# A change to a kernel

A Trainium2 kernel in raw Bass. Each change is traced through the code before it is run; then its result is given, and at the end why.

## The inputs

From the reference program:

~~~python
kernel_name = 'mk_metaformer_d2_conv_nchw384_r4_8709e0'
~~~

The reference program's inputs, by name, type and shape:

~~~text
x: float32 [4, 96, 56, 56]
L0_conv_w_v: float32 [96, 1, 3, 3]
L0_conv_b_v: float32 [96]
L0_conv_w_q: float32 [96, 1, 3, 3]
L0_conv_b_q: float32 [96]
L0_conv_w_k: float32 [96, 1, 3, 3]
L0_conv_b_k: float32 [96]
L0_conv_w_off1: float32 [96, 1, 3, 3]
L0_conv_b_off1: float32 [96]
L0_conv_ln_g: float32 [96]
L0_conv_ln_b: float32 [96]
L0_conv_w_off2: float32 [2, 96]
L0_conv_w_out: float32 [96, 96]
L0_ffn_gate_w: float32 [96, 4]
L0_ffn_gate_b: float32 [4]
L0_ffn_w1: float32 [4, 96, 384]
L0_ffn_b1: float32 [4, 384]
L0_ffn_w2: float32 [4, 384, 96]
L0_ffn_b2: float32 [4, 96]
L1_conv_w77: float32 [96, 1, 7, 7]
L1_conv_b77: float32 [96]
L1_conv_w53: float32 [96, 1, 5, 3]
L1_conv_b53: float32 [96]
L1_conv_w35: float32 [96, 1, 3, 5]
L1_conv_b35: float32 [96]
L1_conv_w7w: float32 [96, 1, 1, 7]
L1_conv_w7h: float32 [96, 1, 7, 1]
L1_conv_w5w: float32 [96, 1, 1, 5]
L1_conv_w5h: float32 [96, 1, 5, 1]
L1_ffn_gate_w: float32 [96, 4]
L1_ffn_gate_b: float32 [4]
L1_ffn_w1: float32 [4, 96, 384]
L1_ffn_b1: float32 [4, 384]
L1_ffn_w2: float32 [4, 384, 96]
L1_ffn_b2: float32 [4, 96]
~~~

## The kernel

This version passes the check below. Parts that the changes do not touch are left out, as marked.

~~~python
import math
from collections import namedtuple
from contextlib import ExitStack
import concourse.bass as bass
from concourse import mybir
F32 = mybir.dt.float32
F32R = mybir.dt.float32r
I32 = mybir.dt.int32
U32 = mybir.dt.uint32
ALU = mybir.AluOpType
ACT = mybir.ActivationFunctionType
AX_X = mybir.AxisListType.X
NB, C, SIDE = 4, 96, 56
# ... lines 14 to 18 left out
SUB = 2 * SIDE
NSUB = 4
TILE = NSUB * SUB
TILES = PIX // TILE
# ... lines 23 to 25 left out
G = 3
Q = 4
QPIX = PIX // Q
QROWS = SIDE // Q
QPTS = POINTS // Q
# ... lines 31 to 33 left out
YCOL = QPIX // 2
PAD_A, PAD_C = 1, 3
ROWS_A = QROWS + 2 * PAD_A
CG = 6
CGROUPS = C // CG
# ... lines 39 to 41 left out
K_IN, K_OUT = CG * BAND, CG * QROWS
XCOLS = BANDS * SIDE
# ... lines 44 to 49 left out
HID_RING, H_BANKS, Y_BANKS = 4, 2, 2
XRING = 8
CEN = 3
# ... lines 53 to 59 left out
ATTN_SLOT = {2: 0, 3: 2}
CONV_SLOT = [1, 3, 4, 5]
# ... lines 62 to 69 stand in the diff
              12: [(1, 0)], 13: [(1, 1)], 14: [(1, 2)]}
LEAD_Y = {(11, 5): 0, (11, 6): 1, (11, 7): 2, (11, 9): 3, (12, 0): 4, (12, 3): 5, (12, 7): 6, (12, 9): 7}
LEAD_ADD = {(11, "combine1"): (0, 1), (11, "combine2"): (2,), (11, "combine3"): (3,), (12, "normalize0"): (4,),
            (12, "combine1"): (5,), (12, "combine2"): (6,), (12, "combine3"): (7,)}
ON_PE = {0: ("off", "query", "key", "query"), 1: ("off", "key")}
TAPS_OF = {"value": 0, "key": 1, "off": 2, "query": 3}
STEPS = [(-1, p) for p in range(LEAD)] + [(slot, p) for slot in range(SLOTS) for p in range(TILES)]
Job = namedtuple("Job", "n place kind image tile norm step")
JOBS, PLACED = {}, []
for _slot, _p in STEPS:
    if _slot < 0 or (_slot, _p) in START_JOBS:
        _todo = [what and (what[0][0], int(what[0][1]), what[1]) for what in START_JOBS.get((_slot, _p), [])]
    elif _p <= 2:
        _todo = [(*NORM_SLOT[_slot], 2 * _p + i) for i in (1, 2)] if _slot in NORM_SLOT else []
    elif _p <= 5:
# ... lines 85 to 89 left out
    for _place, (_kind, _image, _tile) in [(i, what) for i, what in enumerate(_todo) if what]:
        _job = Job(len(PLACED), _place, "f" if _kind == "f" else "c", _image, _tile,
                   None if _kind == "f" else (_kind, _image), (_slot, _p))
# ... lines 93 to 98 stand in the diff
    LATE[_step] = [job for job in JOBS[STEPS[_i - 1]] if job.place == 1] if _i > 0 else []
DIRECT = (0, 2, 3)
# ... lines 101 to 109 left out
def attn_stages(slot, p):
# ... lines 111 to 114 left out
    for b, first in ATTN_SLOT.items():
        if slot == first and p >= 3:
            return [(b, p - 3)]
        if slot == first + 1 and p < 3:
            return [(b, p + 4)]
    return []
def conv_chunk(slot, p, c):
    for b, first in enumerate(CONV_SLOT):
        i = ((slot - first) * TILES + p - FILL_STEP) * CHUNKS + c - FILL_CHUNK
# ... lines 124 to 126 left out
def metaformer_kernel(nc, a, out):
    with ExitStack() as ctx:
        def sb(name, shape, dt=F32):
            return ctx.enter_context(nc.sbuf_tensor(name, shape, dt))
        def bank(name):
            return ctx.enter_context(nc.psum_tensor(name, [128, 512], F32))
        def sem(name):
            return ctx.enter_context(nc.semaphore(name))
        def scratch(name, shape):
            return nc.dram_tensor(name, shape, F32, kind="Internal").ap()
# ... lines 137 to 139 left out
        x_in = a["x"].rearrange("b c h w -> b c (h w)")
# ... lines 141 to 151 left out
        ident = sb("ident", [128, 128])
        q_mask = sb("q_mask", [128, Q])
# ... lines 154 to 164 left out
        w_out = sb("w_out", [C, C])
# ... lines 166 to 173 left out
        w_exp = sb("w_exp", [128, G, Q * C])
# ... lines 175 to 187 left out
        w_a, b_a, w_c, w53, w35, w7, w5, b_c = views(all_w)
# ... lines 189 to 202 left out
        hidden = [sb(f"hidden{i}", [128, TILE]) for i in range(HID_RING - 1)]
        hidden3_at = nc.sbuf_base
        hidden.append(sb("hidden3", [128, TILE]))
        w_out_q = hidden[0][0:C, 0:C * Q]
        gate_t = [sb(f"gate_t{i}", [128, 2, TILE]) for i in range(2)]
        part = sb("part", [C, E, TILE])
        pair = sb("pair", [128, 2, TILE])
# ... lines 210 to 214 left out
        parts = [slice(first * NSUB, last * NSUB) for first, last in GATE_TILES]
# ... lines 216 to 226 left out
        vq_mem = sb("vq_mem", [128, 2 * G * QPIX])
        value = vq_mem[:, 0:G * QPIX].rearrange("p (g n) -> p g n", g=G)
        query = vq_mem[:, G * QPIX:2 * G * QPIX].rearrange("p (g n) -> p g n", g=G)
        kon_mem = sb("kon_mem", [128, 2 * G * QPTS + 4 * 2 * G * 128])
        key = kon_mem[:, 0:G * QPTS].rearrange("p (g n) -> p g n", g=G)
        off = kon_mem[:, G * QPTS:2 * G * QPTS].rearrange("p (g n) -> p g n", g=G)
# ... lines 233 to 256 left out
        res_mem = sb("res_mem", [128, CGROUPS * XCOLS])
        x_res = res_mem[0:C, 0:PIX]
        acc = [m[0:K_OUT, 0:CGROUPS * XCOLS].rearrange("p (g n) -> p g n", g=CGROUPS) for m in (vq_mem, res_mem)]
# ... lines 260 to 265 stand in the diff
                                 (pair[:, :, :].rearrange("p i n -> p (i n)"), 7), (hidden[1], 3), (hidden[2], 3)),
                "key": in_blocks((w2[1][:, :, :].rearrange("p j d -> p (j d)"), 9), (toep_own, 18)),
                "query": in_blocks((res_mem, 27))}
        def over(name, shape, dt, at):
            return nc.alloc_sbuf_tensor_at(name, shape, dt, offset=-(-at // 32) * 32)
        w2h = over("w2h", [128, CHUNKS, C], F32R, m2_at)
        w2l = over("w2l", [128, CHUNKS, C], F32R, w_exp_at)
        in_w2 = over("in_w2", [128, 5, TILE], F32R, w2_0_at)
        in_hidden = over("in_hidden", [128, TILE], F32R, hidden3_at)
        in_w1 = over("in_w1", [128, TILE], F32, w1h0_at)
        hid_ring = [hidden[0], hidden[1], hidden[2], in_w1]
        hi_ring = [in_w2[:, 0, :], in_w2[:, 1, :], in_w2[:, 2, :], w1h0_mem[:, TILE:2 * TILE]]
        lo_ring = [in_w2[:, 3, :], in_w2[:, 4, :], in_hidden[:, :], w1h0_mem[:, 2 * TILE:3 * TILE]]
# ... lines 279 to 285 left out
        y_ps = [bank(f"y_ps{i}") for i in range(Y_BANKS)]
        lt_ps, lb_ps, lg_ps, at_ps = bank("lt_ps"), bank("lb_ps"), bank("lg_ps"), bank("at_ps")
# ... lines 288 to 293 stand in the diff
        w_out_ld = sem("w_out_ld")
        small_ld = sem("small_ld")
        taps_spread = sem("taps_spread")
        taps_set = sem("taps_set")
# ... lines 298 to 303 left out
        wexp_ps = sem("wexp_ps")
        w_out_spread = sem("w_out_spread")
        wexp_done = sem("wexp_done")
# ... lines 307 to 337 left out
        g_moved = sem("g_moved")
        gates_st = [[sem(f"gates_st{u}_{i}") for i in range(2)] for u in range(SLOTS)]
# ... lines 340 to 346 stand in the diff
        at_free = sem("at_free")
        o_step = sem("o_step")
# ... lines 349 to 361 left out
        A_PARTS = [("value",), ("value", "query")] + [("value", "off", "key", "query")] * (NB - 2)
# ... lines 363 to 368 left out
        for b, names in ON_PE.items():
# ... lines 370 to 376 stand in the diff
        AT_VAL = [2 if b in ON_PE else 0 for b in range(NB)]
# ... lines 378 to 383 left out
        AT = {user: sum(at_size[kind] for kind, _ in at_order[:i]) for i, user in enumerate(at_order)}
# ... lines 385 to 389 left out
        APPLY, BACK, MOVE, SCORES = 6, 7, 8, 9
# ... lines 391 to 402 stand in the diff
        QUARTER_TILES = [2, 4, 6, 7]
        XQ_LOADS = [sum(Q + (image in DIRECT) for image in range(b + 1)) for b in range(NB)]
        LAST_ROW = PIX // TILE * TILE // SIDE - (Q - 1) * QROWS - TILE // SIDE + PAD_A
# ... lines 406 to 412 left out
        def norm_stores(norm, parity, tiles=TILES):
            return 16 * sum(job.norm == norm and not direct(job) and job.n % 2 == parity and job.tile < tiles for job in PLACED)
        first_f = next(job.n for job in PLACED if job.kind == "f")
# ... lines 416 to 420 left out
            return job.norm is not None and job.norm[0] == "a" and job.norm[1] in DIRECT and job.tile == TILES - 1
# ... lines 422 to 428 stand in the diff
            u, m = (slot, p - 1) if p > 0 else (slot - 1, TILES - 1)
# ... lines 430 to 434 left out
        def ring(tau):
            return slice(tau % XRING * TILE, tau % XRING * TILE + TILE)
        def tile_cols(m):
            return slice(m * TILE, (m + 1) * TILE)
        def spare(b, i):
            return 2 if b == 0 or b == 1 and i < AT_KEY else 0
        def at_bank(b, i):
            return (at_ps, *y_ps)[i % 3] if spare(b, i) else at_ps
# ... lines 443 to 451 left out
        def _(sp):
            sp.dma_start(ident[:, :], a["c_ident"]).then_inc(ident_ld, 16)
            def zero_pads(k):
                sp.wait_ge(pool_set, 2)
                n = pad[k] * SIDE
                for edge in range(2):
                    if k == "a":
                        dst = norm[k][:, :, edge * (n + PIX):edge * (n + PIX) + n].rearrange("b c n -> c b n")
                    else:
                        rows = slice(edge * (PAD_C + SIDE), edge * (PAD_C + SIDE) + PAD_C)
                        dst = norm[k][:, rows].rearrange("b y c x -> b (y c x)").rearrange("b (c n) -> c b n", c=C)
                    sp.dma_start(dst, zeros[0:C, 0:n].unsqueeze(1).broadcast_to([C, NB, n])).then_inc(pads_done[k], 16)
            def const(dst, src):
                sp.dma_start(dst, src).then_inc(const_ld, 16)
# ... lines 466 to 482 left out
            def load_tap_rows():
# ... lines 484 to 494 stand in the diff
                    src = ln_src[k][b]
                    if k == "c":
                        sp.wait_ge(ffn_st[SLOT[0, b]], 16 * (job.tile + 1))
                else:
                    u = job.image
                    src = ffn_src[u]
                    l, b = FFN[u]
                    if l == 0:
                        for q in range(job.tile * TILE // QPIX, -(-(job.tile + 1) * TILE // QPIX)):
                            sp.wait_ge(attn_st[q], 16 * (b + 1))
                    else:
                        sp.wait_ge(conv_st[b], 16 * CG * PARTS)
                sp.dma_start(ln_x[n % 2][:, :], src[:, tile_cols(job.tile)]).then_inc(ln_loaded[n % 2], 16)
            def store_norm(job):
                if job.kind == "c":
                    k, b = job.norm
                    at = job.tile * TILE + pad[k] * SIDE
                    sp.wait_ge(ln_moved, job.n + 1)
                    if direct(job):
                        for g in range(G):
                            sp.dma_start(xq[Q - 1::Q, g, LAST_ROW * SIDE:LAST_ROW * SIDE + TILE],
                                         ln_cm[job.n % 2][32 * g:32 * g + 32, :]).then_inc(xq_direct, 16)
                        return
                    if k == "a":
                        dst, src = norm[k][b][:, at:at + TILE], ln_cm[job.n % 2][:, :]
                    else:
                        dst = norm[k][b][at // SIDE:(at + TILE) // SIDE].rearrange("y c x -> c y x")
                        src = ln_cm[job.n % 2][:, :].rearrange("c (y x) -> c y x", x=SIDE)
                    sp.dma_start(dst, src).then_inc(norm_st[k, b, job.n % 2], 16)
# ... lines 524 to 558 left out
            def load_res(u, m):
                sp.wait_ge(summed, 3 * (TILES * u + m))
                sp.dma_start(res[:, :], ffn_src[u][:, tile_cols(m)]).then_inc(res_ld, 16)
            def store_ffn(u, m):
                sp.wait_ge(summed, 3 * (TILES * u + m + 1))
                sp.dma_start(ffn_dst[u][:, tile_cols(m)], ffn_out[:, :]).then_inc(ffn_st[u], 16)
# ... lines 565 to 588 left out
            def load_taps():
                sp.wait_ge(wc_done, 1)
                with nc.allow_non_contiguous_dma("small"):
# ... lines 592 to 597 left out
                    for i in range(CG):
                        sp.dma_start(bias_c[i * QROWS:(i + 1) * QROWS, :],
                                     bc_dram.rearrange("(c g) -> c g", c=CG)[i:i + 1].broadcast_to([QROWS, CGROUPS]))\
# ... lines 601 to 608 left out
                        "(q j p) c -> j p q c", q=Q, p=SUB)[j], v_tok[:, :, j, :]).then_inc(values_st, 16)
            def store_attn(b, q):
# ... lines 611 to 619 stand in the diff
                jobs = {job.place: job for job in JOBS[slot, p]}
                coming = {job.place: job for job in JOBS.get(after, [])}
                conv = CONV_SLOT.index(slot) if slot in CONV_SLOT else None
                lagging = tile_before(slot, p) if u is not None else None
                if u is not None and p == 0:
                    load_gates(u, 0, 0)
                    if lagging is None:
                        load_gates(u, 0, 1)
# ... lines 628 to 634 stand in the diff
                    load_quarter(0, 1)
                if 0 in stages and slot >= 0:
# ... lines 637 to 651 left out
                if any(stage == (5 if b in ON_PE else 4) for stage, b in stages.items()):
# ... lines 653 to 656 left out
                    if b == 1:
                        for job in PLACED:
                            if from_attn(job):
# ... lines 660 to 662 left out
                    sp.dma_start(x_res[:, :], x_in[b]).then_inc(xres_ld, 16)
# ... lines 664 to 666 left out
                    load_res(u, p)
                if u is not None and p < TILES - 1:
# ... lines 669 to 675 stand in the diff
                        store_values(stages[2], j)
                if 0 in jobs:
# ... lines 678 to 682 left out
                if slot >= 0 and 1 in coming:
                    load_norm(coming[1].n)
                if 2 in stages:
                    for j in range(3, VBLK):
# ... lines 687 to 697 stand in the diff
                    with nc.allow_non_contiguous_dma("small"):
                        sp.dma_start(ref_pos[:, :], a["c_ref_pos"]).then_inc(small_ld, 16)
# ... lines 700 to 702 left out
                if (slot, p) == (-1, 5):
                    for image in range(NB):
                        sp.dma_start(value_pairs[image][0, 0:1], zeros[0:1, 0:C]).then_inc(pads_done["v"], 16)
                    zero_pads("c")
# ... lines 707 to 727 left out
        def _(act):
            act.sem_inc(gelu_done, H_BANKS)
            def load(dst, src):
                act.dma_start(dst, src).then_inc(taps_ld, 16)
            with nc.allow_non_contiguous_dma("small"):
# ... lines 733 to 736 left out
                for dst, src in tap_rows[:4]:
                    load(dst, src)
            act.wait_ge(pool_set, 1)
            act.activation(g_p[0][:, 0, 0:1], zeros[0:SUB, 0:1], ACT.Copy, scale=1.0)
            def apply(job):
# ... lines 742 to 744 left out
                for s in range(NSUB):
                    ins = act.activation(ln_cen[n % CEN][:, s, :], ln_cen[n % CEN][:, s, :], ACT.Copy,
                                         scale=ln_rstd[n % 2][:, s:s + 1])
                ins.then_inc(ln_applied, 1)
            def move(job):
                n = job.n
                act.wait_ge(ln_back, n + 1)
                before = PLACED[n - 2] if n >= 2 else None
# ... lines 753 to 755 left out
                elif before is not None and direct(before):
                    act.wait_ge(xq_direct, 16 * G * (DIRECT.index(before.image) + 1))
                elif before is not None:
                    act.wait_ge(norm_st[(*before.norm, n % 2)], norm_stores(before.norm, n % 2, before.tile + 1))
                if job.kind == "f":
                    tau = f_count(job)
                    if tau >= XRING:
# ... lines 763 to 773 stand in the diff
                size = QPIX // 2 if name == "query" else QPTS
                dst = {"off": off, "key": key, "query": query}[name][:, g, turn * size:(turn + 1) * size]
                act.activation(dst, h_ps[n % H_BANKS][:, 0:size], ACT.Identity,
                               bias=b_a[:, TAPS_OF[name], g:g + 1]).then_inc(cv_free, 1)
# ... lines 778 to 789 left out
            def take_kv(b):
                full(b, AT_KV)
                for h in range(4):
                    r = slice(32 * h, 32 * h + 32)
                    ins = act.activation(kv[r, :, r],
                                         at_bank(b, AT_KV)[r, 0:G * 128].rearrange("p (g n) -> p g n", g=G)[:, :, r],
                                         ACT.Copy, scale=SCALE)
# ... lines 797 to 818 left out
            def attention(b, stage, c):
                if stage == 2 and TURNS <= c < TURNS + VBLK:
                    take_value(b, c - TURNS)
                if b in ON_PE:
# ... lines 823 to 830 left out
                    if (b, stage, c) in KEY_TAKE:
                        take_conv(b, "key", 0, KEY_TAKE[b, stage, c])
# ... lines 833 to 847 left out
            for slot, p in STEPS:
                u = ffn_slot(slot)
                stages = attn_stages(slot, p)
                for c in range(CHUNKS):
                    if u is not None:
# ... lines 853 to 862 left out
                        else:
                            act.wait_ge(hid_used, CHUNKS * k + c + 1)
                            to = hidden[c % HID_RING]
                        act.activation(to[:, :], h_ps[c % H_BANKS][:, 0:TILE], ACT.Gelu,
# ... lines 867 to 875 left out
                    for job in JOBS[slot, p]:
                        if slot < 0 and c == (APPLY_DEEP[job.place] if deep(job) else LEAD_APPLY[job.place] if p != 7 else 8) or slot >= 0 and c == APPLY and job.place == 0:
                            apply(job)
# ... lines 879 to 892 stand in the diff
        @block.gpsimd
        def _(pool):
# ... lines 895 to 901 left out
            def scale_rows(job):
                n = job.n
                pool.wait_ge(ln_var, n + 1)
                if n >= 2:
# ... lines 906 to 911 stand in the diff
            def make_hi(u, m, c):
# ... lines 913 to 916 left out
            def gather(b, first, last):
# ... lines 918 to 920 left out
                for i in range(first, last):
# ... lines 922 to 926 left out
            for slot, p in STEPS:
# ... lines 928 to 947 left out
                if 5 in stages and stages[5] > 0:
# ... lines 949 to 954 stand in the diff
                    gather(stages[3], 0, 4)
# ... lines 956 to 960 left out
        def _(pe):
            pe.sem_inc(hid_used, HID_RING)
            pe.wait_ge(ident_ld, 16)
            def spread_w_out():
# ... lines 965 to 981 stand in the diff
                    pe.wait_ge(ln_centered, same_bank(n) + 1)
                for s in range(NSUB):
                    last = pe.transpose(turn_bank(n)[0:SUB, s * C:(s + 1) * C], src[:, s * SUB:(s + 1) * SUB],
                                        ident[0:C, 0:C])
                last.then_inc(ln_turned, 1)
            def turn_back(job):
# ... lines 988 to 991 left out
                for s in range(NSUB):
                    last = pe.transpose(lb_ps[0:C, s * SUB:(s + 1) * SUB], ln_cen[n % CEN][:, s, :], ident[0:SUB, 0:SUB])
                last.then_inc(ln_back, 1)
            def scores(job):
# ... lines 996 to 1003 left out
                for s in range(NSUB):
                    last = pe.matmul(score_ps[:, :, m * NSUB + s:m * NSUB + s + 1].rearrange("p e s -> p (e s)"),
                                     ln_cm[job.n % 2][:, s * SUB:(s + 1) * SUB], gate_w[FFN[u][0]][:, :],
                                     start=True, stop=True)
                last.then_inc(scored, 1)
            def second_split(k, c):
# ... lines 1010 to 1015 left out
                ps = y_ps[e % Y_BANKS][0:C, 0:TILE]
# ... lines 1017 to 1020 left out
            def second(k, c):
# ... lines 1022 to 1027 left out
                pe.matmul(y_ps[e % Y_BANKS][0:C, 0:TILE], w2[l][:, c, :], hidden[c % HID_RING][:, :],
                          start=(j == 0), stop=(j == CPE - 1)).then_inc(hid_used, 1)
            def first(k, l, c):
# ... lines 1031 to 1039 left out
            def turn(b, i, src, width):
                use(b, max(0, i - spare(b, i)))
                for g in range(G):
                    last = pe.transpose(at_bank(b, i)[0:width, g * 128:(g + 1) * 128], src(g), ident[:, :])
                last.then_inc(at_full, 1)
            def turn_off(b, h):
                if h == 0:
                    if b in ON_PE:
                        pe.wait_ge(cv_free, CV_AT[b, "off"][0] + G)
                    else:
                        pe.wait_ge(a_step, A_AT[b]["key"])
                turn(b, AT_OFF[b] + h, lambda g: off[:, g, h * HPTS:(h + 1) * HPTS], HPTS)
            def turn_value(b, j):
                if j == 0:
                    pe.wait_ge(a_step, A_AT[b]["value"] + G * 9)
                turn(b, AT_VAL[b] + j, lambda g: value[:, g, j * SUB:(j + 1) * SUB], SUB)
            def turn_key(b, h):
                if h == 0:
                    if b in ON_PE:
                        pe.wait_ge(cv_free, CV_AT[b, "key"][0] + G)
                    else:
                        pe.wait_ge(a_step, A_AT[b]["query"])
                turn(b, AT_KEY + h, lambda g: key[:, g, h * HPTS:(h + 1) * HPTS], HPTS)
            def keys_values(b):
                pe.wait_ge(val_done, b + 1)
                use(b, AT_KV)
                for g in range(G):
                    for h in range(2):
                        last = pe.matmul(at_bank(b, AT_KV)[:, g * 128:(g + 1) * 128], val_t[:, h, g * 128:(g + 1) * 128],
                                         key_t[:, h, g * 128:(g + 1) * 128], start=(h == 0), stop=(h == 1))
                last.then_inc(at_full, 1)
            def times_w_out(b, g):
                use(b, AT_M2 + max(0, g - spare(b, AT_M2)))
                pe.matmul(at_bank(b, AT_M2 + g)[:, 0:Q * C], kv[:, g, :], w_exp[:, g, :], start=True, stop=True)\
                    .then_inc(at_full, 1)
            def times_query(b, i):
                if i == 0:
                    if "query" in ON_PE.get(b, ()):
                        pe.wait_ge(cv_free, CV_AT[b, "query"][-1] + G)
# ... lines 1079 to 1082 left out
                for g in range(G):
                    last = pe.matmul(at_bank(b, AT_Y + i)[0:C, 0:YCOL], m2[:, g, q * C:(q + 1) * C],
                                     query[:, g, h * YCOL:(h + 1) * YCOL], start=(g == 0), stop=(g == G - 1))
                last.then_inc(at_full, 1)
            def tap_conv(b, name, turn, g):
                n = CV_AT[b, name][turn] + g
# ... lines 1089 to 1096 stand in the diff
                side, nr = SIDE // stride, QROWS // 2
                ps = h_ps[n % H_BANKS][:, 0:nr * side].rearrange("p (r x) -> p r x", x=side)
                rows = xq[:, g, :].rearrange("p (r x) -> p r x", x=SIDE)
                order = [(0, 1)] + [(dy, dx) for dy in range(3) for dx in range(3) if (dy, dx) != (0, 1)]
                for i, (dy, dx) in enumerate(order):
                    x0, x1 = 1 if dx == 0 else 0, side - 1 if dx == 2 and stride == 1 else side
                    c0, r0 = stride * x0 + dx - 1, turn * nr + dy
                    last = pe.matmul(ps[:, :, x0:x1], diag[name][9 * g + dy * 3 + dx],
                                     rows[:, r0:r0 + stride * (nr - 1) + 1:stride, c0:c0 + stride * (x1 - x0 - 1) + 1:stride],
                                     start=(i == 0), stop=(i == 8))
                last.then_inc(cv_full, 1)
            def attention(b, stage, c):
                if b in ON_PE:
                    if (b, stage) in ((0, 0), (1, 1)) and c in (1, 2, 3):
                        tap_conv(b, "off", 0, c - 1)
                    if stage == 1 and c in ((0, 1), (8, 10))[b]:
                        turn_off(b, ((0, 1), (8, 10))[b].index(c))
                    if b == 0 and (stage, c) in QUERY_CONV:
                        tap_conv(b, "query", *QUERY_CONV[stage, c])
                    if (b, stage, c) in KEY_CONV:
                        tap_conv(b, "key", 0, KEY_CONV[b, stage, c])
# ... lines 1118 to 1123 left out
                if stage == 6:
                    if c == KV_CHUNK:
                        keys_values(b)
                    elif M2_CHUNK <= c < M2_CHUNK + G:
                        times_w_out(b, c - M2_CHUNK)
                    elif b > 0 and Y_CHUNK <= c < Y_CHUNK + 2 * Q:
# ... lines 1130 to 1133 left out
            def turn_gates(u, i):
                pe.wait_ge(g_step, G_STEPS * (2 * u + i + 1))
                pe.transpose(gate_ps[i], g_s[i][:, :, :].rearrange("p e s -> p (e s)"), ident[0:SUB, 0:SUB])\
                    .then_inc(g_turned, 1)
            def make_toeplitz(n, i):
# ... lines 1139 to 1143 left out
                for j, ro in enumerate(rows):
                    last = pe.matmul(at_ps[0:K_IN, j * CGROUPS * 7:(j + 1) * CGROUPS * 7],
                                     pick[:, CG * (QROWS - 1 - ro):CG * (QROWS - 1 - ro) + K_IN], taps_cd[:, :],
                                     start=True, stop=True)
                last.then_inc(at_full, 1)
            def conv_fill(b, f, i):
# ... lines 1150 to 1153 left out
                for n in range(FILL_MM * i, min(14, FILL_MM * (i + 1))):
# ... lines 1155 to 1157 left out
                    last = pe.matmul(ps[:, :, x0:x1], toep(g, dx), xt[:, :, g, x0 + dx - 3:x1 + dx - 3],
                                     start=(n % 7 == 0), stop=(n % 7 == 6))
                    if n == 13:
                        last.then_inc(at_full, 1)
            seconds = 0
            for slot, p in STEPS:
# ... lines 1164 to 1170 left out
                for c in range(CHUNKS):
                    if u is not None:
                        first(TILES * u + p, FFN[u][0], c)
# ... lines 1174 to 1203 left out
                            seconds += 1
                if u is not None and (u not in SPLIT_SLOTS or (slot, p) == STEPS[-1]):
# ... lines 1206 to 1214 stand in the diff
        @block.vector
        def _(dve):
# ... lines 1217 to 1239 left out
            def expand_w_out():
                dve.wait_ge(w_out_ld, 16 * 2)
# ... lines 1242 to 1253 stand in the diff
                    ins.then_inc(wc_chain_sem, 1)
                    n_wc[0] += 1
# ... lines 1256 to 1261 left out
                for w, n in ((w7, 7), (w5, 5)):
                    o = (7 - n) // 2
                    for g in range(G):
                        for i in range(n):
                            row = wcv[:, g, o + i, o:o + n]
                            ins = dve.scalar_tensor_tensor(row, w[:, 1, g, :], w[:, 0, g, i:i + 1], row,
                                                           ALU.mult, ALU.add)
                    wc_chain(ins)
                wc_chain(dve.tensor_tensor(b_c[:, 0], b_c[:, 0], b_c[:, 1], ALU.add))
                dve.wait_ge(ident_ld, 16)
                dve.tensor_reduce(group_of[:, :], ident[0:K_IN, 0:K_IN].rearrange("p (r c) -> p c r", c=CG),
# ... lines 1273 to 1275 left out
            def normalize(job):
# ... lines 1277 to 1291 left out
                dve.tensor_tensor(ln_cen[n % CEN][:, :, :],
                                  turn_bank(n)[0:SUB, 0:NSUB * C].rearrange("p (s c) -> p s c", s=NSUB),
                                  ln_mv[:, :, 0:1].broadcast_to([SUB, NSUB, C]), ALU.subtract).then_inc(ln_centered, 1)
# ... lines 1295 to 1299 left out
            def combine(u, m, e):
# ... lines 1301 to 1305 left out
                dve.scalar_tensor_tensor(part[:, e, :], y_ps[e % Y_BANKS][0:C, 0:TILE], b2[l][:, e:e + 1],
                                         gate_t[e // 2][0:C, e % 2, :], ALU.add, ALU.mult).then_inc(y_used, 1)
            def sum_pairs(u, m):
                k = TILES * u + m
                dve.wait_ge(y_used, Y_BANKS + E * (k + 1))
                dve.tensor_tensor(pair[0:C, :, :], part[:, 0:2, :], part[:, 2:4, :], ALU.add).then_inc(summed, 1)
            def sum_experts(u, m):
                k = TILES * u + m
                dve.wait_ge(summed, 3 * k + 1)
                dve.tensor_tensor(part[:, 0, :], pair[0:C, 0, :], pair[0:C, 1, :], ALU.add).then_inc(summed, 1)
# ... lines 1316 to 1324 left out
            def taps3(out_ap, in_ap, n, g, at, step, stride):
# ... lines 1326 to 1330 left out
                for i, (dy, dx) in enumerate(order):
# ... lines 1332 to 1335 left out
                    src = rows_in[:, dy:dy + stride * (nr - 1) + 1:stride, c0:c0 + stride * (x1 - x0 - 1) + 1:stride]
# ... lines 1337 to 1363 left out
            def spread_taps(n, i):
                dve.wait_ge(at_full, AT["gen", n] + i + 1)
                rows = min(QROWS - i * GEN_RO, GEN_RO)
                for g0, groups, part_t in toep_parts[n:]:
                    src = at_ps[0:K_IN, 0:rows * CGROUPS * 7].rearrange("p (r t) -> p t r", r=rows)[
                        :, g0 * 7:(g0 + groups) * 7]
                    shape = [K_IN, groups * 7, CG, rows]
# ... lines 1371 to 1495 left out
            def rank_gates(u, h):
# ... lines 1497 to 1503 left out
                for i in range(E):
                    for js, compare in ((slice(0, i), ALU.is_gt), (slice(i + 1, E), ALU.is_ge)):
                        if js.start < js.stop:
                            shape = [SUB, js.stop - js.start, subs[h]]
# ... lines 1508 to 1567 left out
            for slot, p in STEPS:
# ... lines 1569 to 1574 left out
                if (slot, p) == (-1, 5):
                    dve.wait_ge(taps_set, 1)
# ... lines 1577 to 1596 left out
                for i, name in enumerate(order):
                    till = len(ops) * sum(share[:i + 1]) // sum(share)
                    if at == 0 and till > 0 and 0 in by_stage:
                        dve.wait_ge(xq_ld, 16 * XQ_LOADS[by_stage[0]])
                        dve.wait_ge(xq_direct, 16 * G * sum(image <= by_stage[0] for image in DIRECT))
# ... lines 1602 to 1625 left out
                    if (slot, p) in GEN_STEP and name in ("split_late", "combine1", "normalize1", "combine2"):
                        spread_taps(GEN_STEP[slot, p], ("split_late", "combine1", "normalize1", "combine2").index(name))
# ... lines 1628 to 1647 left out
                    if u is not None:
# ... lines 1649 to 1654 left out
                        if name == "sum":
# ... lines 1656 to 1659 left out
                            sum_residual(*owner[name])
                if (slot, p) == (0, 1):
# ... lines 1662 to 1670 stand in the diff
            combine(*last, E - 1)
            sum_pairs(*last)
            sum_experts(*last)
            sum_residual(*last)
def _constants():
    import numpy as np
    q_mask = (np.arange(128)[:, None] % Q == np.arange(Q)[None, :]).astype(np.float32)
# ... lines 1678 to 1682 left out
    return {"c_to_quarters": to_quarters, "c_ident": np.eye(128, dtype=np.float32), "c_q_mask": q_mask,
            "c_ref_pos": np.ascontiguousarray(ref_pos)}
def kernel(**inputs):
# ... lines 1686 to 1690 left out
    for name, value in {**inputs, **_constants()}.items():
        v = np.ascontiguousarray(value)
        arrays[f"in_{name}"] = v
        aps[name] = nc.dram_tensor(f"in_{name}", v.shape, mybir.dt.from_np(v.dtype), kind="ExternalInput").ap()
# ... lines 1695 to 1698 left out
~~~

## The check

Each version is built for the chip and then run in the instruction-level simulator with its race detector on. The run must end, and the outputs must be finite and agree with the reference within bounds. A version can fail by a data race, a semaphore race, a deadlock, NaN or inf, wrong values, a read of memory that it has not written, or a refusal by the build. The simulator fills memory that was never written with NaN and refuses most reads of bytes that still belong to an earlier tile.

## Change 1, to the kernel above

~~~diff
--- before.py
+++ after.py
@@ -62,8 +62,8 @@
 LEAD = 15
 START_JOBS = {(-1, 0): [("a0", 0), ("a0", 1)], (-1, 1): [("a0", 2), ("a0", 3)], (-1, 2): [("a0", 4), ("a0", 5)],
               (-1, 3): [("a0", 6), ("a1", 0)], (-1, 4): [("a1", 1), ("a1", 2)], (-1, 5): [("a1", 3)],
-              (-1, 7): [("a1", 4)], (-1, 8): [("a1", 5), ("a1", 6)], (-1, 9): [("a2", 0), ("a2", 1)],
-              (-1, 10): [("a2", 2), ("a2", 3)], (-1, 11): [("a2", 4), ("f0", 0)], (-1, 12): [("f0", 1), ("f0", 2)],
+              (-1, 7): [("a1", 4), ("a1", 5)], (-1, 8): [("a1", 6), ("a2", 0)], (-1, 9): [("a2", 1), ("a2", 2)],
+              (-1, 10): [None, ("a2", 3)], (-1, 11): [("a2", 4), ("f0", 0)], (-1, 12): [("f0", 1), ("f0", 2)],
               (-1, 13): [("f0", 3), ("f0", 4)], (-1, 14): [("f0", 5), ("f0", 6)], (0, 0): [("a2", 5)],
               (0, 2): [None, ("a2", 6)]}
 START_ATTN = {5: [(0, 0)], 6: [(0, 1)], 7: [(0, 2)], 8: [(0, 3)], 9: [(0, 4)], 10: [(0, 5)], 11: [(0, 6)],
@@ -93,6 +93,8 @@
         PLACED.append(_job)
         JOBS[_slot, _p].append(_job)
 DEEP = 5
+EARLY = [(0, 1), (1, 2), (2, 4), (4, 7), (7, 10)]
+EARLY_JOBS = EARLY[-1][1]
 LATE, LATE_FIRST = {}, {}
 for _i, _step in enumerate(STEPS):
     LATE_FIRST[_step] = [job for job in JOBS[STEPS[_i - 1]] if job.place == 0 and 0 < _i <= DEEP]
@@ -260,6 +262,10 @@
         toep_parts = []
         for mem, g0, n in ((toep_own, 0, T_OWN), (pix_mem, T_OWN, T_PIX), (kon_mem, T_OWN + T_PIX, T_ATT)):
             toep_parts.append((g0, n, mem[0:K_IN, 0:n * 7 * K_OUT].rearrange("p (t c r) -> p t c r", c=CG, r=QROWS)))
+        gate_mem = [t[:, :, :].rearrange("p i n -> p (i n)") for t in gate_t]
+        pair_mem = pair[:, :, :].rearrange("p i n -> p (i n)")
+        off_runs = {(0, 7): gate_mem[0], (7, 9): gate_mem[1], (9, 14): gate_mem[1][:, 256:], (14, 18): pair_mem,
+                    (18, 21): pair_mem[:, 512:], (21, 24): hidden[1], (24, 27): hidden[2]}
         def in_blocks(*mems):
             return [mem[:, 128 * i:128 * i + 128] for mem, n in mems for i in range(n)]
         diag = {"off": in_blocks(*[(gate_t[i][:, :, :].rearrange("p i n -> p (i n)"), 7) for i in range(2)],
@@ -288,6 +294,7 @@
         gate_ps = [lg_ps[0:E * n, 128 + 128 * i:128 + 128 * i + SUB] for i, n in enumerate(subs)]
         score_ps = lg_ps[0:SUB, 0:SE].rearrange("p (e s) -> p e s", e=E)
         ident_ld = sem("ident_ld")
+        early_ld = [sem(f"early_ld{i}") for i in range(len(EARLY))]
         taps_ld = sem("taps_ld")
         const_ld = sem("const_ld")
         late_ld = sem("late_ld")
@@ -340,7 +347,8 @@
         xq_ld = sem("xq_ld")
         xq_direct = sem("xq_direct")
         a_step = sem("a_step")
-        diag_set = sem("diag_set")
+        pool_diag_set = sem("pool_diag_set")
+        key_diag_set = sem("key_diag_set")
         cv_full = sem("cv_full")
         cv_free = sem("cv_free")
         at_full = sem("at_full")
@@ -370,7 +378,7 @@
             for i, name in enumerate(names):
                 CV_AT.setdefault((b, name), []).append(sum(G * len(ON_PE[image]) for image in range(b)) + G * i)
         CV_END = [sum(G * len(ON_PE[image]) for image in range(b + 1)) for b in ON_PE]
-        DIAGS = ("off", "query", "key")
+        DIAG_RUNS = {"off": 7, "query": 10}
         AT_USES = 2 + VBLK + 2 + 1 + G + 2 * Q
         AT_KEY, AT_KV, AT_M2, AT_Y = 2 + VBLK, 4 + VBLK, 5 + VBLK, 5 + VBLK + G
         AT_OFF = [0 if b in ON_PE else VBLK for b in range(NB)]
@@ -391,12 +399,12 @@
         LATE_APPLY, LATE_BACK, LATE_MOVE, LATE_SCORES = 1, 2, 3, 5
         LEAD_APPLY, LEAD_BACK, LEAD_MOVE, LEAD_SCORES, LEAD_LATE_MOVE = (3, 8), 8, 9, 10, 2
         OFF_TAKE = {(0, 0, 2): (0,), (0, 0, 5): (1,), (0, 0, 6): (2,), (1, 1, 2): (0, 1, 2)}
-        QUERY_CONV = {(1, 3): (0, 0), (1, 5): (0, 1), (2, 10): (0, 2), (3, 8): (1, 0), (3, 10): (1, 1), (4, 3): (1, 2)}
-        QUERY_TAKE = {(1, 5): (0, 0), (1, 8): (0, 1), (2, 11): (0, 2), (3, 10): (1, 0), (3, 11): (1, 1), (4, 4): (1, 2)}
-        KEY_CONV = {(0, 2, 11): 0, (0, 3, 2): 1, (0, 3, 3): 2, (1, 1, 4): 0, (1, 1, 5): 1, (1, 1, 7): 2}
-        KEY_TAKE = {(0, 3, 0): 0, (0, 3, 3): 1, (0, 3, 4): 2, (1, 1, 5): 0, (1, 1, 6): 1, (1, 1, 8): 2}
-        DIAG_AT = {(4, 3): ("off", 0), (4, 5): ("off", 1), (4, 10): ("off", 2), (5, 1): ("query", 0),
-                   (5, 4): ("query", 1), (5, 7): ("query", 2), (6, 2): ("key", 0), (6, 6): ("key", 1), (6, 9): ("key", 2)}
+        QUERY_CONV = {(0, 9): (0, 0), (0, 10): (0, 1), (1, 3): (0, 2), (1, 9): (1, 0), (2, 10): (1, 1), (3, 3): (1, 2)}
+        QUERY_TAKE = {(0, 11): (0, 0), (1, 2): (0, 1), (1, 5): (0, 2), (2, 2): (1, 0), (3, 2): (1, 1), (3, 4): (1, 2)}
+        KEY_CONV = {(0, 1, 4): 0, (0, 1, 5): 1, (0, 1, 7): 2, (1, 1, 4): 0, (1, 1, 5): 1, (1, 1, 7): 2}
+        KEY_TAKE = {(0, 1, 6): 0, (0, 1, 8): 1, (0, 1, 9): 2, (1, 1, 5): 0, (1, 1, 6): 1, (1, 1, 8): 2}
+        DIAG_AT = {(5, 2): 0, (5, 5): 1, (5, 8): 2}
+        DIAG_POOL = {2: ((0, 7), (7, 9), (9, 14)), 3: ((14, 18), (18, 21), (21, 24), (24, 27)), 4: ((0, 9), (9, 18), (18, 27))}
         BACK_DEEP, MOVE_DEEP, APPLY_DEEP = 8, (3, 8), (4, 9)
         const_count = [0]
         BAND_TILES = [3, 4, 6, 7]
@@ -422,7 +430,7 @@
         def from_attn(job):
             return job.kind == "f" and job.image == 0
         def loads(n):
-            return 16 * sum(job.n % 2 == n % 2 and not from_attn(job) for job in PLACED[:n + 1])
+            return 16 * sum(job.n % 2 == n % 2 and not from_attn(job) for job in PLACED[EARLY_JOBS:n + 1])
         def f_count(job):
             return TILES * job.image + job.tile
         def tile_before(slot, p):
@@ -484,11 +492,20 @@
                 with nc.allow_non_contiguous_dma("small"):
                     for dst, src in tap_rows[4:]:
                         sp.dma_start(dst, src).then_inc(taps_ld, 16)
+            def load_early(i):
+                first, last = EARLY[i]
+                cut = min(last, TILES)
+                if first < cut:
+                    sp.dma_start(vq_mem[0:C, first * TILE:cut * TILE], x_in[0][:, first * TILE:cut * TILE])\
+                        .then_inc(early_ld[i], 16)
+                else:
+                    sp.dma_start(vq_mem[0:C, first * TILE:last * TILE], x_in[1][:, (first - TILES) * TILE:(last - TILES) * TILE])\
+                        .then_inc(early_ld[i], 16)
             def load_norm(n):
                 job = PLACED[n]
-                if from_attn(job):
+                if from_attn(job) or n < EARLY_JOBS:
                     return
-                if n >= 2:
+                if n >= EARLY_JOBS + 2:
                     sp.wait_ge(ln_turned, n - 1)
                 if job.kind == "c":
                     k, b = job.norm
@@ -611,9 +628,13 @@
                 sp.wait_ge(at_free, AT["attn", b] + AT_Y + 2 * (q + 1))
                 cols = slice(q * QPIX, (q + 1) * QPIX)
                 sp.dma_start(x_attn[b][:, cols], x_res[:, cols]).then_inc(attn_st[q], 16)
-            load_norm(0)
-            load_norm(1)
+            for i in range(len(EARLY)):
+                load_early(i)
             load_tap_rows()
+            sp.dma_start(w_out[:, :], a["L0_conv_w_out"]).then_inc(w_out_ld, 16)
+            sp.dma_start(q_mask[:, :], a["c_q_mask"]).then_inc(w_out_ld, 16)
+            zero_pads("a")
+            load_norm(EARLY_JOBS)
             for (slot, p), after in zip(STEPS, STEPS[1:] + [None]):
                 u = ffn_slot(slot)
                 stages = {stage: b for b, stage in attn_stages(slot, p)}
@@ -628,7 +649,7 @@
                         load_res(u, 0)
                 if 6 in stages:
                     store_attn(stages[6], 0)
-                if 0 in coming:
+                if 0 in coming and coming[0].n != EARLY_JOBS:
                     load_norm(coming[0].n)
                 if slot < 0 and p == 3:
                     load_quarter(0, 0)
@@ -669,7 +690,7 @@
                     load_gates(u, p + 1, 0)
                 if 6 in stages:
                     store_attn(stages[6], 1)
-                if slot < 0 and 1 in coming:
+                if slot < 0 and 1 in coming and coming[1].n != EARLY_JOBS:
                     load_norm(coming[1].n)
                 if 2 in stages:
                     for j in range(3):
@@ -687,11 +708,6 @@
                         store_values(stages[2], j)
                 if 6 in stages:
                     store_attn(stages[6], 3)
-                if (slot, p) == (-1, 1):
-                    zero_pads("a")
-                if (slot, p) == (-1, 2):
-                    sp.dma_start(w_out[:, :], a["L0_conv_w_out"]).then_inc(w_out_ld, 16)
-                    sp.dma_start(q_mask[:, :], a["c_q_mask"]).then_inc(w_out_ld, 16)
                 if (slot, p) == (-1, 4):
                     load_constants()
                 if (slot, p) == (-1, 4):
@@ -763,11 +779,11 @@
                         act.wait_ge(h_full, CHUNKS * (tau - XRING + 1))
                     act.copy(xh[:, ring(tau)], lb_ps[0:C, 0:TILE])
                 act.copy(ln_cm[n % 2][:, :], lb_ps[0:C, 0:TILE]).then_inc(ln_moved, 1)
-            def make_diag(name, g):
+            def make_key_diag(g):
                 for t in range(9):
-                    ins = act.activation(diag[name][9 * g + t], ident[:, :], ACT.Copy,
-                                         scale=w_a[:, TAPS_OF[name], g, t:t + 1])
-                ins.then_inc(diag_set, 1)
+                    ins = act.activation(diag["key"][9 * g + t], ident[:, :], ACT.Copy,
+                                         scale=w_a[:, TAPS_OF["key"], g, t:t + 1])
+                ins.then_inc(key_diag_set, 1)
             def take_conv(b, name, turn, g):
                 n = CV_AT[b, name][turn] + g
                 act.wait_ge(cv_full, n + 1)
@@ -879,14 +895,14 @@
                         if c == (MOVE if slot >= 0 else LEAD_MOVE) and job.place == 0 and not deep(job):
                             move(job)
                     if slot < 0 and (p, c) in DIAG_AT:
-                        make_diag(*DIAG_AT[p, c])
+                        make_key_diag(DIAG_AT[p, c])
                     for b, stage in stages:
                         attention(b, stage, c)
                     if (slot, p) in GATE_STEP and c == (8, 11 if u in SPLIT_SLOTS else 10)[GATE_STEP[slot, p][1]]:
                         exp_scores(*GATE_STEP[slot, p])
                     if (slot, p) in GATE_TURN and c == (gate_chunk(slot, p) + 1 if slot >= 0 else 10):
                         take_gates(*GATE_TURN[slot, p])
-                if (slot, p) == (-1, 2):
+                if (slot, p) == (-1, 1):
                     act.wait_ge(taps_spread, 1)
                     act.copy(all_w[:, :], at_ps[:, 0:CONV_W]).then_inc(taps_set, 1)
         N_CONST = const_count[0]
@@ -906,6 +922,13 @@
                     pool.wait_ge(ln_applied, n - 1)
                 pool.tensor_tensor(ln_rstd[n % 2][:, :], ln_ve[n % 2][:, :], minus_half[0:SUB, 0:NSUB], ALU.pow)\
                     .then_inc(ln_scale, 1)
+            def make_diags(name, first, last):
+                blocks = off_runs[first, last] if name == "off" else res_mem[:, 128 * first:]
+                shape = [128, last - first, 128]
+                taps = w_a[:, TAPS_OF[name]].rearrange("p g t -> p (g t)")[:, first:last]
+                pool.tensor_tensor(blocks[:, 0:128 * (last - first)].rearrange("p (t n) -> p t n", n=128),
+                                   ident[:, :].unsqueeze(1).broadcast_to(shape), taps.unsqueeze(2).broadcast_to(shape),
+                                   ALU.mult).then_inc(pool_diag_set, 1)
             def scale_off(b):
                 pool.wait_ge(o_var, b + 1)
                 pool.tensor_tensor(o_rstd[:, :], o_ve[:, :], minus_half[0:HPTS, :], ALU.pow).then_inc(o_scale, 1)
@@ -949,6 +972,12 @@
                     gather(stages[5], 10, 14)
                 if 1 in jobs:
                     scale_rows(jobs[1])
+                if slot < 0 and p in DIAG_POOL:
+                    if p == 2:
+                        pool.wait_ge(ident_ld, 16)
+                        pool.wait_ge(taps_set, 1)
+                    for first, last in DIAG_POOL[p]:
+                        make_diags("query" if p == 4 else "off", first, last)
                 if 2 in stages and stages[2] in ON_PE:
                     gather(stages[2], 0, 8 if stages[2] == 0 else 4)
                 if 3 in stages and stages[3] not in ON_PE:
@@ -965,17 +994,19 @@
                 pe.wait_ge(w_out_spread, 1)
                 pe.wait_ge(taps_set, 1)
                 for g in range(G):
-                    if g > 0:
-                        pe.wait_ge(wexp_done, g)
-                    pe.matmul(at_ps[:, 0:C], w_out_q[:, g * 128:(g + 1) * 128], ident[0:C, 0:C],
-                              start=True, stop=True).then_inc(wexp_ps, 1)
-                pe.wait_ge(wexp_done, G)
+                    last = pe.matmul(at_ps[:, g * C:(g + 1) * C], w_out_q[:, g * 128:(g + 1) * 128], ident[0:C, 0:C],
+                                     start=True, stop=True)
+                last.then_inc(wexp_ps, 1)
+                pe.wait_ge(wexp_done, 1)
             def turn_in(job):
                 n = job.n
                 src = ln_x[n % 2]
                 if from_attn(job):
                     src = x_res[:, tile_cols(job.tile)]
                     pe.wait_ge(at_free, AT["attn", 0] + AT_Y + -(-(job.tile + 1) * TILE // YCOL))
+                elif n < EARLY_JOBS:
+                    src = vq_mem[0:C, tile_cols(n)]
+                    pe.wait_ge(early_ld[[first <= n < last for first, last in EARLY].index(True)], 16)
                 else:
                     pe.wait_ge(ln_loaded[n % 2], loads(n))
                 if same_bank(n) >= 0:
@@ -1089,8 +1120,10 @@
                 if n == CV_AT[b, "off"][0]:
                     pe.wait_ge(xq_ld, 16 * XQ_LOADS[b])
                     pe.wait_ge(xq_direct, 16 * G * sum(image <= b for image in DIRECT))
-                if turn == 0:
-                    pe.wait_ge(diag_set, G * DIAGS.index(name) + g + 1)
+                if turn == 0 and name == "key":
+                    pe.wait_ge(key_diag_set, g + 1)
+                elif turn == 0:
+                    pe.wait_ge(pool_diag_set, DIAG_RUNS[name])
                 if n >= H_BANKS:
                     pe.wait_ge(cv_free, n - H_BANKS + 1)
                 stride = 1 if name == "query" else 2
@@ -1206,9 +1239,9 @@
                     while seconds <= at:
                         second(*divmod(seconds, CHUNKS))
                         seconds += 1
-                if (slot, p) == (-1, 4):
+                if (slot, p) == (-1, 3):
                     spread_w_out()
-                if (slot, p) == (-1, 2):
+                if (slot, p) == (-1, 1):
                     pe.wait_ge(taps_ld, 16 * N_TAPS)
                     pe.matmul(at_ps[:, 0:CONV_W], to_quarters[:, :], rows_w[:, :], start=True, stop=True)\
                         .then_inc(taps_spread, 1)
@@ -1242,12 +1275,12 @@
                 dve.tensor_copy(w_out_q.rearrange("p (c q) -> p c q", q=Q),
                                 w_out[:, :].unsqueeze(2).broadcast_to([C, C, Q]))\
                     .then_inc(w_out_spread, 1)
-                for g in range(G):
-                    dve.wait_ge(wexp_ps, g + 1)
-                    for q in range(Q):
-                        ins = dve.tensor_scalar(w_exp[:, g, q * C:(q + 1) * C], at_ps[:, 0:C], q_mask[:, q:q + 1], None,
-                                                ALU.mult)
-                    ins.then_inc(wexp_done, 1)
+                dve.wait_ge(wexp_ps, 1)
+                for q in range(Q):
+                    ins = dve.tensor_scalar(w_exp[:, :, q * C:(q + 1) * C],
+                                            at_ps[:, 0:G * C].rearrange("p (g c) -> p g c", g=G),
+                                            q_mask[:, q:q + 1], None, ALU.mult)
+                ins.then_inc(wexp_done, 1)
             def fold_taps():
                 n_wc = [0]
                 def wc_chain(ins):
@@ -1662,9 +1695,9 @@
                     split_weights(1)
                 if (slot, p) == (3, 4):
                     split_w2(0, range(E))
-                if (slot, p) == (-1, 4):
+                if (slot, p) == (-1, 3):
                     expand_w_out()
-                if (slot, p) == (-1, 9):
+                if (slot, p) == (-1, 10):
                     fold_taps()
             last = (SLOTS - 1, TILES - 1)
             make_lo(*last, CHUNKS - 1)
~~~

### Trace

1. The hunks, in order.
 - START_JOBS: steps 7 to 10 of the lead are regrouped, and step 10 gets `None` in place 0.
 - EARLY, EARLY_JOBS = 10: new.
 - off_runs, gate_mem, pair_mem: views over gate_t, pair, hidden[1], hidden[2].
 - early_ld[5] is added; diag_set becomes pool_diag_set and key_diag_set; DIAGS becomes DIAG_RUNS.
 - QUERY and KEY tables for image 0 move; DIAG_AT shrinks to key; DIAG_POOL is new.
 - loads(n) counts from job 10. load_early fills vq_mem; load_norm skips n < 10.
 - w_out, q_mask and zero_pads("a") move to the SP start.
 - make_key_diag stays on ACT. The all_w copy and tap spread move from step 2 to 1.
 - make_diags is on Pool, for off and query.
 - spread_w_out and expand_w_out use one semaphore step and at_ps columns 0:288, at step 3.
 - turn_in reads vq_mem; tap_conv has new waits; fold_taps moves from step 9 to 10.

2. START_JOBS numbering. Steps 0 to 5 give jobs 0-1, 2-3, 4-5, 6-7, 8-9, 10. Formerly step 7 held 11, step 8 held 12-13, step 9 held 14-15, step 10 held 16-17. Now step 7 holds 11-12, step 8 13-14, step 9 15-16, step 10 17 in place 1. The sequence a1/4, a1/5, a1/6, a2/0 to a2/3 keeps each number and parity, so norm_stores counts stand. `what and (...)` and `if what` accept None.

3. Early loads. PIX = 3136, TILE = 448, QPIX = 784; vq_mem is 4704 columns. Runs are columns 0:448, 448:896, 896:1792, 1792:3136, and 3136:4480 from x_in[1] columns 0:1344. Jobs 7, 8, 9 are a1 tiles 0, 1, 2, and `tile_cols(n)` for n=7 is 3136:3584. That matches. The index expression gives 3 for n=4..6 and 4 for n=7..9. Each semaphore has one DMA and the wait is 16.

4. Can a later writer hit vq_mem before PE has read it? The DVE value convolution writes columns 0:2352 from step 5, tiles 0 to 5. DVE has normalized those jobs by then from PSUM banks that PE filled after reading the tiles. ACT writes query columns 2352:4704, first at (0,11), step 5, after `act.wait_ge(cv_full, n + 1)`. PE raised that after an `xq`/diagonal matmul issued behind the transposes of jobs 6 to 9. The Trainium skill's TensorE page states matmuls complete in program order, so those reads are done. Whether an omitted line memsets or overlays vq_mem at the start cannot be seen.

5. ln_loaded. Job 10 waits loads(10) = 16 and job 11 waits 16, each the first on its parity. Job 10 is issued before the loop, and `coming[0].n != EARLY_JOBS` stops a second load. Job 11 is issued at step 6. Job 12 at step 6 waits ln_turned >= 11, which job 10 raised at step 5. Job 13 at step 7 waits 12, job 14 waits 13; jobs 11 and 12 both turn in step 7, as in other two-job steps. The counts agree.

6. Does step 7 stall? `LEAD_APPLY[job.place] if p != 7 else 8` sends both 11 and 12 to chunk 8; job 12 would be there anyway. PE's back turn is at 8 and the move at 9. ACT takes values of image 0 in this step. Image 1 has stage 2 in step 14, also with two jobs. The exact PE turn_in chunk is omitted. No printed line closes a cycle.

7. Pool diagonals. off_runs: (0,7) is 896 columns of gate_t[0]; (7,9) columns 0:256 and (9,14) 256:896 of gate_t[1]; (14,18) 0:512 and (18,21) 512:896 of pair; (21,24) and (24,27) are 384 of 448 columns in hidden[1] and hidden[2]. This equals the diag["off"] block map. Query needs 27*128 = 3456 columns of res_mem, which has at least PIX and holds the same blocks as before. All operands are SBUF fp32, legal on Pool. Increments: 3+4 = 7 for off, +3 = 10 for query, equal to DIAG_RUNS.

8. Who orders w_a and ident for Pool? `pool.wait_ge(ident_ld, 16)` and `pool.wait_ge(taps_set, 1)` at p=2 stand before all the writes. taps_set comes from ACT at the end of step 1, which waits taps_spread from PE, also end of step 1. That also puts the PE read of rows_w before any of these Pool writes. `all_w` is one ACT copy, complete when taps_set rises.

9. Key diagonals: ACT at (5,2), (5,5), (5,8); PE uses them from (1,4), step 6, waiting key_diag_set g+1. Image 1 takes them again with values already reached.

10. Convolution order. CV_AT for image 0: off 0, query 3 and 9, key 6. PE issue: off 0-2; (0,9) n3, (0,10) n4, (1,3) n5, key (1,4),(1,5),(1,7) n6-8, (1,9) n9, (2,10) n10, (3,3) n11. It is monotone. ACT takes: (0,11) n3, (1,2) n4, (1,5) n5, (1,6) n6, (1,8) n7, (1,9) n8, (2,2) n9, (3,2) n10, (3,4) n11. Also monotone.

11. Could the two-bank ring deadlock? Conv n waits cv_free >= n-1. n7 at (1,5) needs n5, taken at ACT (1,5), whose conv was at (1,3). n8 at (1,7) needs n6, taken at (1,6). n9 at (1,9) needs n7, taken at (1,8). n11 at (3,3) needs n9, taken at (2,2). No cycle. Image 0's turn_key still waits CV_AT key + G = 9 and times_query waits 12.

12. w_exp. at_ps gets three products at 0:96, 96:192, 192:288, 1152 bytes, one bank. Each start=True clears only bits; nothing accumulates, so by the skill's PSUM page the earlier data stays. `pe.wait_ge(taps_set, 1)` protects ACT's previous read of at_ps. One increment after the last matmul covers all by order; DVE waits 1, writes [128,3,96] four times, and PE waits wexp_done 1 before later at_ps use. DVE raises w_out_spread at the end of step 3 and PE waits in its own step 3: no crossing.

13. SP start. zero_pads waits pool_set 2, a Pool start event; it precedes job 10's load, while the early tiles are already issued. w_out and q_mask have their own buffers, and w_out_ld still totals 32.

14. fold_taps at the end of step 10 delays wc_done. load_taps on SP waits it; the step where it is called is omitted. The printed lines show nothing DVE needs in step 10 that SP would issue behind that wait.

15. Weighing: the riskiest new access is the staging of x in vq_mem, closed by ln_turned before DVE's value writes and by cv_full before ACT's query writes. The remaining exposure is in unprinted overlays and the SP step of load_taps. The forecast is a pass.

Verdict before the run: it passes the check (chance of passing: 77 in 100).

### Result

The version passed the check.

## Why change 1 passed

A near version deadlocked:

~~~text
DeadlockException: Deadlock detected!
simulate(): machine quiescent with 22 timeline(s) still parked — deadlock:
  core 0 I-14231: parked on SemWait { wait: SyncWait { sync_type: semaphore, id: 132, ant_name: Some("ln_turned"), wait_mode: sem_ge_imm, wait_value: Some(7), wait_reg: None }, receive_overhead_ns: 7 }
  core 0 I-1538: parked on SemWait { wait: SyncWait { sync_type: semaphore, id: 143, ant_name: Some("norm_st_a00"), wait_mode: sem_ge_imm, wait_value: Some(16), wait_reg: None }, receive_overhead_ns: 8 }
[cut]
~~~

From that version to this one:

~~~diff
--- before.py
+++ after.py
@@ -506,5 +506,5 @@
                 if from_attn(job) or n < EARLY_JOBS:
                     return
-                if n >= 2:
+                if n >= EARLY_JOBS + 2:
                     sp.wait_ge(ln_turned, n - 1)
                 if job.kind == "c":
~~~

Ten jobs take their input from `vq_mem`, so `load_norm(EARLY_JOBS)` for job 10 stands on SP before the step loop. `if n >= EARLY_JOBS + 2:` lets jobs 10 and 11 skip `sp.wait_ge(ln_turned, n - 1)`. They are the first users of their `ln_x` buffers, since the early branch of `turn_in` reads `vq_mem`. Job 12 reuses job 10's buffer and waits for 11 turns, the last exactly job 10's turn.

With the near version's `if n >= 2:`, job 10 waits for `ln_turned` 9 before the loop. SP issues its waits in program order, so the loop holding `store_norm` is never reached. ACT's move of job 2 waits for job 0's store, `norm_stores` = 16 on parity 0: this is the printed `norm_st_a00` wait for 16. ACT stops, and the pipeline it feeds never reaches nine turns. The printed `ln_turned` wait for 7 is not SP's, which would be 9. It is likely DVE waiting for job 6; SP's entry is likely in the cut part. The rule comes from the code: a wait ahead of SP's loop may not need progress that depends on stores inside that loop. The message confirms the stall.

On a chip. No chip run of this version is shown, and a pass in the simulator leaves that open.

The trace in hindsight. The forecast was right. Step 5 bears on the deciding place: it puts job 10's load before the loop and gives job 12 the wait for 11. It does not say that job 10 must skip the `ln_turned` wait, nor follow SP's blocked stores; steps 13 and 15 miss this too. Step 7's "at least PIX" is short of 3456 by itself. `res_mem` is 16 * 56 * BANDS = 896 * BANDS columns and must hold 3136, so whole BANDS gives at least 3584. Steps 4, 6 and 14 leaned on left-out lines (overlays, PE's turn chunk, the `load_taps` step); the pass settles those doubts for the simulator.

To carry over. When a prefetch is hoisted ahead of a queue's main loop, check that its buffer-reuse wait starts only at the first real reuse, and that no wait there depends on stores the same queue issues inside the loop.
